# A change to a kernel

A Trainium2 kernel in raw Bass for eight cores. Each change is traced through the code before it is run; then its result is given, and at the end why.

## The inputs

The reference program's inputs, by name, type and shape, before any split over the cores:

~~~text
x: float32 [32, 128, 128]
ctx_1024: float32 [32, 128, 128]
mask_BxSxS2_ik1: int32 [32, 128, 128]
L0_attn_phazor_init_re: float32 [128]
L0_attn_phazor_init_im: float32 [128]
L0_attn_phazor_angle: float32 [128]
L0_attn_ln_minus_ln_phazor_abs: float32 [128]
L0_attn_last_conv_re: float32 [128]
L0_attn_last_conv_im: float32 [128]
L0_attn_ln_phazor_scale: float32 [128]
L0_xattn_Wq: float32 [128, 128]
L0_xattn_bq: float32 [128]
L0_xattn_Wk: float32 [128, 128]
L0_xattn_bk: float32 [128]
L0_xattn_Wv: float32 [128, 128]
L0_xattn_bv: float32 [128]
L0_xattn_Wo: float32 [128, 128]
L0_xattn_bo: float32 [128]
L0_ffn_w_gate: float32 [352, 128]
L0_ffn_w_up: float32 [352, 128]
L0_ffn_w_down: float32 [128, 352]
~~~

## The kernel

This version passes the check below. Parts that the changes do not touch are left out, as marked.

~~~python
from contextlib import ExitStack
import numpy as np
import concourse.bass as bass
from concourse import mybir
F32 = mybir.dt.float32
BF16 = mybir.dt.bfloat16
I32 = mybir.dt.int32
ALU = mybir.AluOpType
ACT = mybir.ActivationFunctionType
AX_X = mybir.AxisListType.X
CORES = 8
P = 128
BATCH = 32
B = BATCH // CORES
S = 128
D = 128
H = 16
DK = D // H
G = 4
NG = H // G
F = 352
NT = -(-F // P)
FT = [(c, min(P, F - c)) for c in range(0, F, P)]
WCOLS = 2 * NT * P + F
BLOCK = 16
NX, NB, NW = D // BLOCK, F // BLOCK, WCOLS // BLOCK
EPS = 1e-5
SCALE = DK ** -0.5
MASKED = -float(2 ** 60)
TINY_SCALE = 1e-12
TURNED = (0, 1, 2)
TIE_DOWN = 1.0 + 2.0 ** -22
MAGIC_UNIT = 2.0 ** 22
LEAST_MAGIC = MAGIC_UNIT * (1.0 + 2.0 ** -7)
TWO_PI = 6.283185307179586
TURN = 6.283185
ROUND = 1.5 * 2.0 ** 23
Q_PARTS = (0, 0, 0, 1, 1, 2)
K_PARTS = (0, 1, 2, 0, 1, 0)
PAIRS = len(Q_PARTS)
Q_GATHERS = ((0, 1), (1, 2), (2, B))
HL = H // 2
TILE = P // 2
MROWS = 2
STEPS = S + 1
PAR = 7
EARLY = PAR + STEPS + P
LATE = 4 * D + 3 + D + H
def build_decoder(nc, x, early, late, ctx, mask, wf, out):
    with ExitStack() as stack:
        def sb(name, shape, dt=F32):
            return stack.enter_context(nc.sbuf_tensor(name, shape, dt))
        def each(name, shape, dt=F32):
            return [sb(f"{name}{b}", shape, dt) for b in range(B)]
        def sem(name):
            return stack.enter_context(nc.semaphore(name))
        bank = [stack.enter_context(nc.psum_tensor(f"bank{i}", [P, 512], F32)) for i in range(8)]
        X = sb("X", [P, B, D])
        EARLY_SB = sb("EARLY_SB", [P, EARLY])
        LATE_SB = sb("LATE_SB", [P, LATE])
        CTXT = sb("CTXT", [P, B * S])
        MI = sb("MI", [P, B * S], I32)
        WF = sb("WF", [P, WCOLS])
        par = EARLY_SB[:, 0:PAR]
        steps = EARLY_SB[:, PAR:PAR + STEPS]
        IF = EARLY_SB[:, PAR + STEPS:EARLY]
        WT = LATE_SB[:, 0:4 * D].rearrange("p (j d) -> p j d", j=4)
        bv = LATE_SB[:, 4 * D + 2:4 * D + 3]
        BO = LATE_SB[:, 4 * D + 3:5 * D + 3]
        heads = LATE_SB[:, 5 * D + 3:LATE]
        IB = sb("IB", [P, P], BF16)
        minus_IB = sb("minus_IB", [P, P], BF16)
        SEL = sb("SEL", [P, H], BF16)
        neg_half = sb("neg_half", [P, 1])
        warm = sb("warm", [P, 2])
        filler = sb("filler", [P, 4 * P], BF16)
        col = sb("col", [P, 7])
        ang = sb("ang", [P, 2, STEPS])
        rnd = sb("rnd", [P, 2, STEPS])
        wave = sb("wave", [P, 2, STEPS])
        mag = sb("mag", [P, S])
        GC = sb("GC", [P, 4])
        AB = sb("AB", [P, 2, S])
        ab_tmp = sb("ab_tmp", [P, 2, S])
        DECAY = sb("DECAY", [P, 2, S])
        carry_tmp = sb("carry_tmp", [P, S])
        carry_sum = sb("carry_sum", [P, S])
        carry = sb("carry", [P, S])
        ST1, ST2, ST3 = (each(f"ST{i}_", [P, 6]) for i in (1, 2, 3))
        MV1, MV2, MV3 = (each(f"MV{i}_", [P, 2]) for i in (1, 2, 3))
        VE1, VE2, VE3 = (each(f"VE{i}_", [P, 1]) for i in (1, 2, 3))
        RS1, RS2, RS3 = (each(f"RS{i}_", [P, 1]) for i in (1, 2, 3))
        XN1 = each("XN1_", [P, D])
        U = each("U", [P, 2, S])
        W = each("W", [P, 2, S])
        M = each("M", [P, 2, S])
        X1 = each("X1_", [P, D])
        X1B = each("X1B", [P, D])
        XN2 = each("XN2_", [P, D])
        XT = each("XT", [P, S])
        QPARTS = sb("QPARTS", [P, 3, B * S], BF16)
        KPARTS = sb("KPARTS", [P, 3, B * S], BF16)
        QS = sb("QS", [P, HL, B * S], BF16)
        KS = sb("KS", [P, HL, B * S], BF16)
        BQK = sb("BQK", [P, 2])
# ... lines 106 to 111 stand in the diff
        PT = [[[sb(f"PT{i}_{r}{e}", [P, G * S]) for e in range(2)] for r in range(2)] for i in range(2)]
        OT = each("OT", [P, 2 * S])
        RZ = each("RZ", [P, H])
        ON = each("ON", [P, D])
        ONT = each("ONT", [P, S])
        X2 = each("X2_", [P, D])
        XC = each("XC", [P, D])
        XQ = each("XQ", [P, D])
        XQT = each("XQT", [P, S])
        SG = each("SG", [P, F])
        GG = each("GG", [P, F])
        HH = each("HH", [P, F])
        HQ = each("HQ", [P, F])
        HQT = each("HQT", [P, NT, S])
        OUT = each("OUT", [P, D])
        WFQ = sb("WFQ", [P, WCOLS])
        WGU = sb("WGU", [P, 2, F])
        WD = sb("WD", [P, NT, D])
        class Fp4:
            def __init__(self, name, width):
                n = width // BLOCK
                self.n = n
                self.max, self.nudged, self.minus_scale, self.inv = (
                    sb(f"{name}_{part}", [P, n]) for part in ("max", "nudged", "minus_scale", "inv"))
                self.norm, self.sum = (sb(f"{name}_{part}", [P, width]) for part in ("norm", "sum"))
                self.grid = self.norm
                self.magic = sb(f"{name}_magic", [P, width], BF16)
        q_w = Fp4("q_w", WCOLS)
        q_x = [Fp4(f"q_x{b}", D) for b in range(B)]
        q_h = [Fp4(f"q_h{b}", F) for b in range(B)]
        x_in = [sem(f"x_in{i}") for i in range(3)]
        early_in, late_in, ctx_in, mask_in, wf_in = (
            sem(f"{n}_in") for n in ("early", "late", "ctx", "mask", "wf"))
        pool_const, filler_ready = sem("pool_const"), sem("filler_ready")
        vz_clear, vz_ones = sem("vz_clear"), sem("vz_ones")
        ib_ready, sel_ready = sem("ib_ready"), sem("sel_ready")
        turn_steps, decay_steps, forward_steps, carry_steps = (
            sem(f"{n}_steps") for n in ("turn", "decay", "forward", "carry"))
        gate_steps, ni_ready = sem("gate_steps"), sem("ni_ready")
        warmed = sem("warmed")
        act_table = sem("act_table")
        ab_ready, carry_ready = sem("ab_ready"), sem("carry_ready")
        stat1, mv1, ve1, rs1, xn1_ready = (sem(n) for n in ("stat1", "mv1", "ve1", "rs1", "xn1_ready"))
        stat2, mv2, ve2, rs2, xn2_ready = (sem(n) for n in ("stat2", "mv2", "ve2", "rs2", "xn2_ready"))
        stat3, mv3, ve3, rs3 = (sem(n) for n in ("stat3", "mv3", "ve3", "rs3"))
        xc_ready = [sem(f"xc_ready{b}") for b in range(B)]
        xn1T_done, u_ready, w_ready, m_ready = (sem(n) for n in ("xn1T_done", "u_ready", "w_ready", "m_ready"))
        x1_done, x1_ready, x1b_ready = sem("x1_done"), sem("x1_ready"), sem("x1b_ready")
        xT_done, xt_ready = sem("xT_done"), sem("xt_ready")
        k_done, v_done, q_done = sem("k_done"), sem("v_done"), sem("q_done")
        kp1_ready, kp2_ready, kp3_ready = (sem(f"k{n}_ready") for n in ("p1", "p2", "p3"))
# ... lines 163 to 169 stand in the diff
        qs_in = [sem(f"qs_in{n}") for n in range(len(Q_GATHERS))]
        qs_in_pool = sem("qs_in_pool")
        s_done, max_done, m1_ready, m2_ready = (sem(n) for n in ("s_done", "max_done", "m1_ready", "m2_ready"))
        mT_done, mt_ready = sem("mT_done"), sem("mt_ready")
        st_done, exp_done, pv_done, ot_ready, oT_done = (
            sem(n) for n in ("st_done", "exp_done", "pv_done", "ot_ready", "oT_done"))
        rz_ready, on_ready, onT_done, ont_ready = (sem(n) for n in ("rz_ready", "on_ready", "onT_done", "ont_ready"))
        x2_done, x2_ready = sem("x2_done"), sem("x2_ready")
        w_max, w_nudged, w_scale, w_inv, w_norm, w_abs, w_magic, w_sum, w_grid, wfq_ready = (
            sem(f"w_{n}") for n in ("max", "nudged", "scale", "inv", "norm", "abs", "magic", "sum", "grid", "q_ready"))
        wT_done, wgu_ready, wd_ready = sem("wT_done"), sem("wgu_ready"), sem("wd_ready")
        x_scaled, h_scaled = ([sem(f"{n}_scaled{b}") for b in range(B)] for n in "xh")
        x_stage = [sem(f"x_stage{b}") for b in range(B)]
        h_stage = [sem(f"h_stage{b}") for b in range(B)]
        xq_ready, hq_ready = ([sem(f"{n}q_ready{b}") for b in range(B)] for n in "xh")
        xqT_done, xqt_ready = sem("xqT_done"), sem("xqt_ready")
        gate_done = sem("gate_done")
        gu_done, sg_ready, gg_ready, hh_ready = sem("gu_done"), sem("sg_ready"), sem("gg_ready"), sem("hh_ready")
        hT_done, hqt_ready = sem("hT_done"), sem("hqt_ready")
        down_done, out_ready = sem("down_done"), sem("out_ready")
        last_hqt_ready, last_out_ready = sem("last_hqt_ready"), sem("last_out_ready")
        out_stored = sem("out_stored")
# ... lines 192 to 197 stand in the diff
        gate_ps, xqT_ps = ([bank[i][:, c] for i in (5, 5, 5, 3)] for c in (slice(0, F), slice(F, F + S)))
        up_ps = [bank[i][:, 0:F] for i in (6, 6, 6, 1)]
        hT_ps = [[bank[i][:, c:c + S] for i, c in at] for at in
                 [((7, 0), (7, S), (7, 2 * S))] * (B - 1) + [((0, 0), (0, S), (1, 0))]]
        down_ps = [bank[7][:, NT * S:NT * S + D]] * (B - 1) + [bank[6][:, 0:D]]
        def row(b):
            return slice(b * S, (b + 1) * S)
        bq, bk = BQK[:, 0:1], BQK[:, 1:2]
        def half(e):
            return slice(e * TILE, (e + 1) * TILE)
        def blocks(a):
            return a.rearrange("p (n e) -> p n e", e=BLOCK)
        def spread(a, n):
            return a.unsqueeze(2).broadcast_to([P, n, BLOCK])
        block = stack.enter_context(nc.Block())
        @block.sync
        def _(sp):
            def load(dst, src, arrived):
                sp.dma_start(dst, src).then_inc(arrived, 16)
            def gather_k(c):
                part = K_PARTS[c]
                sp.wait_ge(ks_clear, 1)
                sp.wait_ge((kp1_ready, kp2_ready, kp3_ready)[part], 1)
                sp.dma_start(KS[c:P:DK, :, :], KPARTS[:, part, :]).then_inc(ks_in, 16)
            def gather_q(n, c):
                part, (first, end) = Q_PARTS[c], Q_GATHERS[n]
                cols = slice(first * S, end * S)
                sp.wait_ge(qs_clear, 1)
                sp.wait_ge((qp1_ready, qp2_ready, qp3_ready)[part], end)
                sp.dma_start(QS[c:P:DK, :, cols], QPARTS[:, part, cols]).then_inc(qs_in[n], 16)
            def store(b):
                if b < B - 1:
                    sp.wait_ge(out_ready, b + 1)
                else:
# ... lines 232 to 268 left out
        def _(pool):
# ... lines 270 to 275 left out
            def mask_bias(b):
                pool.wait_ge(mask_in, 16)
                pool.tensor_scalar(MB[:, row(b)], MI[:, row(b)], 0.0, MASKED, ALU.is_equal, ALU.mult)\
                    .then_inc(mb_ready, 1)
# ... lines 280 to 297 left out
            def gather_q0(c):
# ... lines 299 to 301 left out
                pool.dma_start(QS[c:P:DK, :, row(0)], QPARTS[:, part, row(0)]).then_inc(qs_in_pool, 16)
# ... lines 303 to 309 left out
            def weights(j, step):
                c0, c1 = parts[j]
                w, n0, n1 = slice(c0, c1), c0 // BLOCK, c1 // BLOCK
# ... lines 313 to 328 left out
                                       ALU.mult).then_inc(wfq_ready, 1)
            def divide(q, stage, src):
                pool.wait_ge(stage, 3)
                pool.tensor_tensor(blocks(q.norm[:]), blocks(src[:]), spread(q.inv[:], q.n), ALU.mult)\
                    .then_inc(stage, 1)
            def rescale(q, stage, scaled, dst, dst_ready):
                pool.wait_ge(stage, 7)
                pool.wait_ge(scaled, 1)
                pool.tensor_tensor(blocks(dst[:]), blocks(q.grid[:]), spread(q.minus_scale[:], q.n), ALU.mult)\
                    .then_inc(dst_ready, 1)
            def divide_x(b):
                divide(q_x[b], x_stage[b], XC[b])
            def rescale_x(b):
                rescale(q_x[b], x_stage[b], x_scaled[b], XQ[b], xq_ready[b])
            def divide_h(b):
                divide(q_h[b], h_stage[b], HH[b])
            def rescale_h(b):
                rescale(q_h[b], h_stage[b], h_scaled[b], HQ[b], hq_ready[b])
            pool.wait_ge(pool_const, 2)
            clear_v(0)
            clear_v(1)
            clear_q()
            clear_m()
            power1(0)
            power1(1)
            carry_decay()
            power1(2)
            power1(3)
            power2(0)
            power2(1)
            gather_q0(2)
            gather_q0(4)
            ones_v()
            mask_bias(0)
            power2(2)
            power2(3)
            mask_bias(1)
            weights(0, 0)
            weights(1, 0)
            weights(0, 1)
            weights(2, 0)
            mask_bias(2)
            bias_o(0)
            bias_o(1)
            weights(1, 1)
            weights(2, 1)
            mask_bias(3)
            weights(0, 2)
            weights(0, 3)
            power3(0)
            weights(1, 2)
            weights(1, 3)
            weights(2, 2)
            weights(2, 3)
            bias_o(2)
            bias_o(3)
            power3(1)
            power3(2)
            divide_h(0)
            power3(3)
            divide_h(1)
            rescale_h(0)
            divide_h(2)
            rescale_h(1)
            rescale_h(2)
        @block.scalar
        def _(act):
            def preload():
                act.wait_ge(pool_const, 2)
                act.activation(warm[:, 1:2], warm[:, 0:1], ACT.Exp).then_inc(warmed, 1)
            def decay():
                act.wait_ge(early_in, 16)
                act.activation(col[:, 0:1], par[:, 5:6], ACT.Exp).then_inc(act_table, 1)
            def decay_powers():
                act.wait_ge(decay_steps, 1)
                act.activation(col[:, 2:3], col[:, 1:2], ACT.Exp).then_inc(act_table, 1)
                act.activation(mag[:], steps[:, 1:STEPS], ACT.Exp, scale=col[:, 1:2]).then_inc(act_table, 1)
            def sines():
                act.wait_ge(turn_steps, 7)
                act.activation(wave[:], ang[:], ACT.Sin, scale=TURN).then_inc(act_table, 1)
            def reload():
                act.wait_ge(warmed, 1)
                act.activation(warm[:, 1:2], warm[:, 0:1], ACT.Exp).then_inc(warmed, 1)
            def identity():
                act.activation(IB[:], IF, ACT.Identity).then_inc(ib_ready, 1)
            def minus_identity():
                act.activation(minus_IB[:], IF, ACT.Identity, scale=-1.0).then_inc(ni_ready, 1)
            def first_x():
                act.dma_start(X[:, 0:1, :], x[:, 0:1, :]).then_inc(x_in[0], 16)
            def forward_terms():
                act.wait_ge(act_table, 4)
                act.wait_ge(gate_steps, 2)
                act.activation(ab_tmp[:], wave[:, :, 0:S], ACT.Identity, scale=GC[:, 1:2]).then_inc(forward_steps, 1)
            def carry_sin():
                act.wait_ge(act_table, 4)
                act.wait_ge(gate_steps, 2)
                act.activation(carry_tmp[:], wave[:, 1, 1:STEPS], ACT.Identity, scale=GC[:, 3:4])\
                    .then_inc(carry_steps, 1)
            def order_wq():
                act.wait_ge(late_in, 16)
                act.activation(WQ[:].rearrange("p (e c) -> p e c", e=2),
                               WT[:, 0, :].rearrange("p (c e) -> p e c", e=2), ACT.Identity).then_inc(wq_ready, 1)
            def take_bias():
                act.wait_ge(bias_done, 1)
                act.activation(BQK[:], bias_ps, ACT.Identity).then_inc(bias_ready, 1)
            def keys():
                act.wait_ge(k_done, 1)
                act.wait_ge(bias_ready, 1)
                act.activation(KPARTS[:, 0, :], k_ps, ACT.Identity, bias=bk).then_inc(kp1_ready, 1)
            def values():
                act.wait_ge(v_done, 1)
                act.wait_ge(vz_ones, 2)
                v = v_ps.rearrange("p (r e d) -> p r e d", e=2, d=DK)
                vz = VZ[:].rearrange("p b (r e) c -> p (b r) e c", e=2)
                for e in range(2):
                    act.activation(vz[:, :, e, DK * e:DK * (e + 1)], v[:, :, e, :], ACT.Identity).then_inc(v_ready, 1)
            def selector():
                act.wait_ge(late_in, 16)
                act.activation(SEL[:], heads, ACT.Identity).then_inc(sel_ready, 1)
            def keys_second():
                act.wait_ge(k_less, 1)
                act.activation(KPARTS[:, 1, :], k_ps, ACT.Identity, bias=bk).then_inc(kp2_ready, 1)
            def keys_third():
                act.wait_ge(k_less, 2)
                act.activation(KPARTS[:, 2, :], k_ps, ACT.Identity, bias=bk).then_inc(kp3_ready, 1)
            def take_x1(b):
                act.wait_ge(stat2, b + 1)
                act.activation(X1[b][:], x1_ps, ACT.Identity).then_inc(x1_ready, 1)
            def take_xT(b):
                act.wait_ge(xT_done, b + 1)
                act.activation(XT[b][:], xT_ps, ACT.Identity).then_inc(xt_ready, 1)
            def take_q(b):
                act.wait_ge(q_done, b + 1)
                act.activation(QPARTS[:, 0, row(b)], q_ps, ACT.Identity, bias=bq).then_inc(qp1_ready, 1)
            def second_q(b):
                act.wait_ge(q_less, 2 * b + 1)
                act.activation(QPARTS[:, 1, row(b)], q_ps, ACT.Identity, bias=bq).then_inc(qp2_ready, 1)
            def third_q(b):
                act.wait_ge(q_less, 2 * b + 2)
                act.activation(QPARTS[:, 2, row(b)], q_ps, ACT.Identity, bias=bq).then_inc(qp3_ready, 1)
            def take_weights():
                act.wait_ge(wT_done, 1)
                act.activation(WGU[:, 0, :], gate_ps[0], ACT.Identity).then_inc(wgu_ready, 1)
                act.activation(WGU[:, 1, :], up_ps[0], ACT.Identity).then_inc(wgu_ready, 1)
# ... lines 473 to 478 stand in the diff
            def exps(b, r, e):
                act.wait_ge(st_done, 2 * b + r + 1)
                if b >= 2:
                    act.wait_ge(pv_done, b - 1)
                act.activation(PT[b % 2][r][e][:], bank[2 + e][:], ACT.Exp, scale=SCALE).then_inc(exp_done, 1)
            def take_o(b):
                act.wait_ge(pv_done, b + 1)
                act.activation(OT[b][:], pv_ps, ACT.Identity).then_inc(ot_ready, 1)
            def take_on(b):
                act.wait_ge(onT_done, b + 1)
                act.activation(ONT[b][:], onT_ps, ACT.Identity, bias=bv).then_inc(ont_ready, 1)
            def take_x2(b):
                act.wait_ge(stat3, b + 1)
                act.activation(X2[b][:], x2_ps, ACT.Identity).then_inc(x2_ready, 1)
            def turned(b):
                act.wait_ge(mv3, b + 1)
                act.wait_ge(x2_ready, b + 1)
                act.activation(XC[b][:], X2[b][:], ACT.Identity, bias=MV3[b][:, 0:1], scale=-1.0)\
                    .then_inc(xc_ready[b], 1)
            def take_xq(b):
                act.wait_ge(xqT_done, b + 1)
                act.activation(XQT[b][:], xqT_ps[b], ACT.Identity).then_inc(xqt_ready, 1)
            def gate(b):
                act.wait_ge(gate_done, b + 1)
                act.activation(SG[b][:], gate_ps[b], ACT.Tanh, scale=0.5).then_inc(sg_ready, 1)
            def absolute_x(b):
                act.wait_ge(x_stage[b], 4)
                act.activation(q_x[b].magic[:], q_x[b].norm[:], ACT.Abs, scale=MAGIC_UNIT).then_inc(x_stage[b], 1)
            def absolute_h(b):
                act.wait_ge(h_stage[b], 4)
                act.activation(q_h[b].magic[:], q_h[b].norm[:], ACT.Abs, scale=MAGIC_UNIT).then_inc(h_stage[b], 1)
            def weights_abs(j):
                w = slice(j * NT * P, min((j + 1) * NT * P, WCOLS))
                act.wait_ge(w_norm, j + 1)
                act.activation(q_w.magic[:, w], q_w.norm[:, w], ACT.Abs, scale=MAGIC_UNIT).then_inc(w_abs, 1)
            def take_h(b):
                act.wait_ge(hT_done, b + 1)
                i = 7 if b < B - 1 else 0
                act.activation(HQT[b][:, 0:NT - 1, :], bank[i][:, 0:(NT - 1) * S], ACT.Identity).then_inc(hqt_ready, 1)
                rows = FT[-1][1]
                if b < B - 1:
                    act.activation(HQT[b][0:rows, NT - 1, :], hT_ps[b][NT - 1][0:rows, :], ACT.Identity)\
                        .then_inc(hqt_ready, 1)
            def take_out(b):
                act.wait_ge(down_done, b + 1)
                act.activation(OUT[b][:], down_ps[b], ACT.Identity).then_inc(out_ready, 1)
            first_x()
            decay()
            minus_identity()
            identity()
            decay_powers()
            sines()
            carry_sin()
            forward_terms()
            preload()
            order_wq()
            take_bias()
            keys()
            take_x1(0)
            keys_second()
# ... lines 539 to 549 stand in the diff
            selector()
# ... lines 551 to 560 stand in the diff
            weights_abs(1)
            take_mT(0)
            third_q(3)
            exps(0, 0, 0)
            exps(0, 0, 1)
            exps(0, 1, 0)
            exps(0, 1, 1)
            take_mT(1)
            weights_abs(2)
            take_o(0)
            exps(1, 0, 0)
            exps(1, 0, 1)
            take_on(0)
            exps(1, 1, 0)
            take_x2(0)
            exps(1, 1, 1)
            take_mT(2)
            take_o(1)
            turned(0)
            exps(2, 0, 0)
            exps(2, 0, 1)
            take_on(1)
            exps(2, 1, 0)
            exps(2, 1, 1)
            take_x2(1)
            turned(1)
            take_weights()
            take_mT(3)
            absolute_x(0)
            take_o(2)
            exps(3, 0, 0)
            exps(3, 0, 1)
            take_xq(0)
            absolute_x(1)
            take_on(2)
# ... lines 596 to 624 left out
        def _(dve):
# ... lines 626 to 649 left out
            def decays():
                dve.wait_ge(act_table, 2)
                dve.tensor_scalar(DECAY[:], steps[:, 0:S].unsqueeze(1).broadcast_to([P, 2, S]), 1.0, col[:, 2:3],
# ... lines 653 to 703 left out
            def turn_back(b):
                dve.wait_ge(xn1T_done, b + 1)
                dve.wait_ge(act_table, 4)
                dve.tensor_tensor(U[b][:], xn1T_ps.unsqueeze(1).broadcast_to([P, 2, S]), wave[:, :, 0:S],
# ... lines 708 to 731 left out
            def weights_magic(j):
                w = slice(j * NT * P, min((j + 1) * NT * P, WCOLS))
# ... lines 734 to 739 left out
            def maxima(b, r, e):
                dve.wait_ge(s_done, 2 * b + r + 1)
                dve.tensor_reduce(NM[b][:, e * HL + G * r:e * HL + G * (r + 1)],
                                  bank[e][:].rearrange("p (j k) -> p j k", j=G),
                                  AX_X, ALU.max).then_inc(max_done, 1)
            def max_first(b):
                dve.wait_ge(max_done, NG * (b + 1))
# ... lines 747 to 759 left out
            def normalise(b):
                dve.wait_ge(rz_ready, b + 1)
                dve.tensor_tensor(ON[b][:].rearrange("p (t e d) -> p t e d", e=2, d=DK),
                                  o[:, :, 0:16].rearrange("p t (e d) -> p t e d", e=2),
                                  RZ[b][:].rearrange("p (t e) -> p t e", e=2).unsqueeze(3)
                                  .broadcast_to([P, H // 2, 2, DK]), ALU.mult).then_inc(on_ready, 1)
# ... lines 766 to 774 left out
            def quantise(step, q, stage, src, src_ready, scaled, dst, dst_ready, least):
# ... lines 776 to 798 left out
                else:
                    dve.wait_ge(stage, 7)
                    dve.wait_ge(scaled, 1)
                    dve.tensor_tensor(blocks(dst[:]), blocks(q.grid[:]), spread(q.minus_scale[:], q.n), ALU.mult)\
# ... lines 803 to 1011 left out
        def _(pe):
            def keep_warm(n, when, b=0):
# ... lines 1014 to 1018 left out
                if when == 'scores done':
                    pe.wait_ge(exp_done, NG * B)
                spare = bank[7] if when in ('queries turned', 'weights taken') else bank[2]
# ... lines 1022 to 1030 left out
            def add_carry(b):
# ... lines 1032 to 1035 left out
                pe.matmul(x1_ps, IF, X[:, b, :], start=True, stop=False, skip_group_check=True)
                pe.matmul(x1_ps, carry[:], IF, start=False, stop=False, skip_group_check=True)
            def add_conv(b):
                pe.wait_ge(m_ready, b + 1)
                pe.matmul(x1_ps, M[b][:, 0, :], IF, start=False, stop=False, skip_group_check=True)
                pe.matmul(x1_ps, M[b][:, 1, :], IF, start=False, stop=True, skip_group_check=True)\
                    .then_inc(x1_done, 1)
            def turn_x2(b):
                pe.wait_ge(xn2_ready, b + 1)
                if b >= 1:
                    pe.wait_ge(xt_ready, b)
                pe.transpose(xT_ps, XN2[b][:], IF).then_inc(xT_done, 1)
            def by_half(dst, w, src):
                for e in range(2):
                    mm = pe.matmul(dst[half(e), :], w[:, e:P:2], src, start=True, stop=True)
                return mm
            def order_bias():
                pe.wait_ge(late_in, 16)
                by_half(bias_ps, IF, LATE_SB[:, 4 * D:4 * D + 2]).then_inc(bias_done, 1)
            def project_q(b):
                pe.wait_ge(xt_ready, b + 1)
                pe.wait_ge(bias_ready, 1)
                if b >= 1:
                    pe.wait_ge(qp3_ready, b)
                if b == 0:
                    pe.wait_ge(wq_ready, 1)
                pe.matmul(q_ps, WQ[:], XT[b][:], start=True, stop=True).then_inc(q_done, 1)
            def less_q(b, part):
                pe.wait_ge((qp1_ready, qp2_ready)[part], b + 1)
                pe.matmul(q_ps, minus_IB[:], QPARTS[:, part, row(b)], start=False, stop=True,
                          skip_group_check=True).then_inc(q_less, 1)
            def less_k(part):
                pe.wait_ge((kp1_ready, kp2_ready)[part], 1)
                pe.wait_ge(ni_ready, 1)
                pe.matmul(k_ps, minus_IB[:], KPARTS[:, part, :], start=False, stop=True,
                          skip_group_check=True).then_inc(k_less, 1)
            def project_k():
                pe.wait_ge(late_in, 16)
                pe.wait_ge(ctx_in, 16)
                by_half(k_ps, WT[:, 1, :], CTXT[:]).then_inc(k_done, 1)
            def project_v():
# ... lines 1077 to 1101 stand in the diff
                                       KS[half(e), G * r + j, row(b)],
                                       start=False, stop=(j == G - 1), skip_group_check=True)
                mm.then_inc(s_done, 1)
            def turn_max(b):
                pe.wait_ge(m2_ready, b + 1)
                if b == 0:
                    pe.wait_ge(x1_ready, B)
                if b == B - 1:
# ... lines 1110 to 1121 stand in the diff
                                  QS[half(e), G * r + j, row(b)],
                                  start=False, stop=False, skip_group_check=True)
            def less_max(b, r):
                pe.wait_ge(mt_ready, b + 1)
                if b == 0 and r == 0:
                    pe.wait_ge(sel_ready, 1)
                for j in range(G):
                    l = G * r + j
                    for e in range(2):
                        mm = pe.matmul(bank[2 + e][:, j * S:(j + 1) * S],
                                       SEL[half(e), l:l + 1].broadcast_to([TILE, S]), MT[b][half(e), :],
                                       start=False, stop=(j == G - 1), skip_group_check=True)
                mm.then_inc(st_done, 1)
            def weigh_v(b, r):
                pe.wait_ge(exp_done, NG * b + 2 * r + 2)
                if r == 0 and b == 0:
                    pe.wait_ge(qp3_ready, B)
                elif r == 0:
                    pe.wait_ge(x2_ready, b)
                for e in range(2):
                    for t in range(4):
                        h = 8 * r + 2 * t + e
                        mm = pe.matmul(pv_ps[32 * t:32 * (t + 1), r * S:(r + 1) * S], VZ[:, b, h, :],
                                       PT[b % 2][r][e][:, t * S:(t + 1) * S], start=(e == 0), stop=(e == 1),
                                       skip_group_check=True, tile_position=(0, 32 * t))
                if r == 1:
                    mm.then_inc(pv_done, 1)
            def turn_o(b):
                pe.wait_ge(ot_ready, b + 1)
                for r in range(2):
                    mm = pe.transpose(oT_ps[:, r * S:(r + 1) * S], OT[b][:, r * S:(r + 1) * S], IF)
                mm.then_inc(oT_done, 1)
            def turn_on(b):
                pe.wait_ge(on_ready, b + 1)
                pe.transpose(onT_ps, ON[b][:], IF).then_inc(onT_done, 1)
            def project_o(b):
                pe.wait_ge(x1b_ready, b + 1)
                pe.wait_ge(ont_ready, b + 1)
                pe.matmul(x2_ps, IF, X1B[b][:], start=True, stop=False, skip_group_check=True)
                pe.matmul(x2_ps, ONT[b][:], WT[:, 3, :], start=False, stop=True, skip_group_check=True)\
                    .then_inc(x2_done, 1)
            def turn_weights():
                pe.wait_ge(u_ready, B)
                pe.wait_ge(x1_ready, B)
                pe.wait_ge(xt_ready, B)
                pe.wait_ge(wfq_ready, 3)
                for side, dst in enumerate((gate_ps[0], up_ps[0])):
                    for j, (c, rows) in enumerate(FT):
                        at = (side * NT + j) * P
                        pe.transpose(dst[:, c:c + rows], WFQ[0:rows, at:at + P], IF[0:rows, 0:rows])
                for j, (c, rows) in enumerate(FT):
                    at = 2 * NT * P + c
                    mm = pe.transpose(hT_ps[0][j][0:rows, :], WFQ[:, at:at + rows], IF)
                mm.then_inc(wT_done, 1)
            def turn_xq(b):
# ... lines 1177 to 1182 stand in the diff
                    pe.wait_ge(exp_done, NG * B)
                pe.transpose(xqT_ps[b], XQ[b][:], IF).then_inc(xqT_done, 1)
            def gate_up(b):
                pe.wait_ge(xqt_ready, b + 1)
                pe.wait_ge(wgu_ready, 2)
                if b == B - 1:
                    pe.wait_ge(max_done, NG * B)
                elif b >= 1:
                    pe.wait_ge(hh_ready, b)
                pe.matmul(gate_ps[b], XQT[b][:], WGU[:, 0, :], start=True, stop=True).then_inc(gate_done, 1)
                pe.matmul(up_ps[b], XQT[b][:], WGU[:, 1, :], start=True, stop=True).then_inc(gu_done, 1)
            def turn_h(b):
                pe.wait_ge(hq_ready[b], 1)
                if b == 0:
                    pe.wait_ge(wd_ready, NT)
                elif b < B - 1:
                    pe.wait_ge(out_ready, b)
                else:
                    pe.wait_ge(max_done, NG * B)
                for j, (c, rows) in enumerate(FT):
                    mm = pe.transpose(hT_ps[b][j][0:rows, :], HQ[b][:, c:c + rows], IF)
                mm.then_inc(hT_done, 1)
            def down(b):
                pe.wait_ge(hqt_ready, 2 * (b + 1))
                pe.wait_ge(x2_ready, b + 1)
                pe.matmul(down_ps[b], IF, X2[b][:], start=True, stop=False, skip_group_check=True)
                for j, (c, rows) in enumerate(FT):
                    mm = pe.matmul(down_ps[b], HQT[b][0:rows, j, :], WD[0:rows, j, :], start=False,
                                   stop=(j == NT - 1), skip_group_check=True)
                mm.then_inc(down_done, 1)
            def last_down():
                b = B - 1
                pe.wait_ge(hh_ready, b)
                for j in (2, 0, 1):
                    rows = FT[j][1]
                    if j == 2:
                        pe.wait_ge(last_hqt_ready, 1)
                    else:
                        pe.wait_ge(hqt_ready, 2 * b + 1)
                    mm = pe.matmul(down_ps[b], HQT[b][0:rows, j, :], WD[0:rows, j, :], start=(j == 2),
                                   stop=(j == 1), skip_group_check=True)
                mm.then_inc(down_done, 1)
            keep_warm(11, 'start')
            turn_x(0)
            keep_warm(4, 'start')
            turn_x(1)
            order_bias()
            keep_warm(2, 'start')
            project_k()
            add_carry(0)
            add_conv(0)
            less_k(0)
            turn_x(2)
            project_v()
            add_carry(1)
            less_k(1)
            add_conv(1)
            turn_x2(0)
            keep_warm(2, 'start')
            project_q(0)
            turn_x(3)
            add_carry(2)
            add_conv(2)
            less_q(0, 0)
            keep_warm(2, 'start')
            less_q(0, 1)
            turn_x2(1)
            keep_warm(2, 'start')
            project_q(1)
            add_carry(3)
            less_q(1, 0)
            add_conv(3)
# ... lines 1255 to 1304 stand in the diff
            less_max(3, 0)
            turn_o(2)
            keep_warm(1, 'weights taken')
# ... lines 1308 to 1313 stand in the diff
            gate_up(0)
            weigh_v(3, 0)
            weigh_v(3, 1)
            turn_xq(1)
            keep_warm(1, 'scores done')
            turn_o(3)
            gate_up(1)
            turn_on(3)
            keep_warm(2, 'scores done')
            project_o(3)
            keep_warm(4, 'scores done')
            turn_xq(2)
            keep_warm(2, 'scores done')
            gate_up(2)
            keep_warm(6, 'scores done')
            turn_xq(3)
            keep_warm(2, 'scores done')
            gate_up(3)
            turn_h(0)
            keep_warm(3, 'scores done')
            down(0)
            keep_warm(2, 'scores done')
            turn_h(1)
            keep_warm(3, 'scores done')
            down(1)
            keep_warm(2, 'scores done')
            turn_h(2)
            keep_warm(5, 'scores done')
            turn_h(3)
            down(2)
            last_down()
def kernel(x, ctx_1024, mask_BxSxS2_ik1, L0_attn_phazor_init_re, L0_attn_phazor_init_im, L0_attn_phazor_angle,
           L0_attn_ln_minus_ln_phazor_abs, L0_attn_last_conv_re, L0_attn_last_conv_im, L0_attn_ln_phazor_scale,
           L0_xattn_Wq, L0_xattn_bq, L0_xattn_Wk, L0_xattn_bk, L0_xattn_Wv, L0_xattn_bv, L0_xattn_Wo, L0_xattn_bo,
# ... lines 1348 to 1377 left out
    for c in range(CORES):
        rows = slice(c * B, (c + 1) * B)
# ... lines 1380 to 1391 left out
~~~

## The check

Each version is built for the chip and then run in the instruction-level simulator with its race detector on. The run must end, and the outputs must be finite and agree with the reference within bounds. A version can fail by a data race, a semaphore race, a deadlock, NaN or inf, wrong values, a read of memory that it has not written, or a refusal by the build. The simulator fills memory that was never written with NaN and refuses most reads of bytes that still belong to an earlier tile.

## Change 1, to the kernel above

~~~diff
--- before.py
+++ after.py
@@ -106,6 +106,7 @@
         WQ = sb("WQ", [P, D])
         VZ = sb("VZ", [P, B, H, 32])
         MB = sb("MB", [P, B * S], BF16)
+        MBT = sb("MBT", [P, B * S], BF16)
         NM = each("NM", [P, H])
         MS = sb("MS", [P, B, 2, G, H], BF16)
         MT = each("MT", [P, S], BF16)
@@ -163,7 +164,8 @@
         qp1_ready, qp2_ready, qp3_ready = (sem(f"q{n}_ready") for n in ("p1", "p2", "p3"))
         k_less, q_less = sem("k_less"), sem("q_less")
         v_ready = sem("v_ready")
-        mb_ready = sem("mb_ready")
+        mb_ready, mbT_done, mbt_ready = sem("mb_ready"), sem("mbT_done"), sem("mbt_ready")
+        far_done, farT_done = sem("far_done"), sem("farT_done")
         ks_in = sem("ks_in")
         ks_clear, qs_clear, ms_clear = sem("ks_clear"), sem("qs_clear"), sem("ms_clear")
         bias_done, bias_ready, wq_ready = sem("bias_done"), sem("bias_ready"), sem("wq_ready")
@@ -192,6 +194,7 @@
         k_ps, v_ps = bank[0][:], bank[1][:]
         q_ps, bias_ps = bank[4][:, 0:S], bank[4][:, S:S + 2]
         xn1T_ps, x1_ps, xT_ps = bank[5][:, 0:S], bank[6][:, 0:D], bank[7][:, 0:S]
+        mbT_ps = bank[5][:, 384:384 + S // 2].bitcast(BF16)
         mT_ps = bank[6][:, 384:384 + S // 2].bitcast(BF16)
         pv_ps, oT_ps = bank[4][:, 0:2 * S], bank[4][:, 2 * S:4 * S]
         onT_ps, x2_ps = bank[4][:, 0:S], bank[4][:, S:2 * S]
@@ -473,6 +476,9 @@
                 for j, (c, rows) in enumerate(FT):
                     act.activation(WD[0:rows, j, :], hT_ps[0][j][0:rows, :], ACT.Identity)\
                         .then_inc(wd_ready, 1)
+            def take_mask(b):
+                act.wait_ge(mbT_done, b + 1)
+                act.activation(MBT[:, row(b)], mbT_ps, ACT.Identity).then_inc(mbt_ready, 1)
             def take_mT(b):
                 act.wait_ge(mT_done, b + 1)
                 act.activation(MT[b][:], mT_ps, ACT.Identity).then_inc(mt_ready, 1)
@@ -539,11 +545,13 @@
             keys_third()
             take_xT(0)
             take_x1(1)
+            take_mask(0)
             take_q(0)
             second_q(0)
             third_q(0)
             take_xT(1)
             take_x1(2)
+            take_mask(1)
             take_q(1)
             values()
             second_q(1)
@@ -551,10 +559,12 @@
             take_x1(3)
             third_q(1)
             take_xT(2)
+            take_mask(2)
             take_q(2)
             second_q(2)
             take_xT(3)
             third_q(2)
+            take_mask(3)
             take_q(3)
             weights_abs(0)
             second_q(3)
@@ -1077,25 +1087,51 @@
                 for b in range(B):
                     mm = pe.matmul(v_ps[:, row(b)], CTXT[:, row(b)], WT[:, 2, :], start=True, stop=True)
                 mm.then_inc(v_done, 1)
-            def scores(b, r):
+            def turn_mask(b):
+                pe.wait_ge(mb_ready, b + 1)
+                pe.wait_ge(ib_ready, 1)
+                if b >= 1:
+                    pe.wait_ge(mbt_ready, b)
+                pe.transpose(mbT_ps, MB[:, row(b)], IB[:]).then_inc(mbT_done, 1)
+            def add_mask(dst, m, b, g, first):
+                return pe.matmul(dst[:].rearrange("p (j s) -> p j s", j=G)[:, :, half(g)], m[half(g), row(b)],
+                                 IB[half(g), half(g)].unsqueeze(1).broadcast_to([TILE, G, TILE]),
+                                 start=first, stop=False, skip_group_check=True)
+            def far_mask(b, r):
                 n = 2 * b + r
                 if n == 0:
                     pe.wait_ge(kp3_ready, 1)
                     pe.wait_ge(v_ready, 2)
+                if r == 0:
+                    pe.wait_ge(mbt_ready, b + 1)
+                for e in range(2):
+                    if n >= 1:
+                        pe.wait_ge(max_done, 2 * n - 1 + e)
+                    mm = add_mask(bank[e], MBT, b, 1 - e, True)
+                mm.then_inc(far_done, 1)
+            def far_mask_T(b, r):
+                n = 2 * b + r
+                if n == 0:
                     pe.wait_ge(ib_ready, 1)
-                    pe.wait_ge(ks_in, 16 * PAIRS)
                 if r == 0:
                     pe.wait_ge(mb_ready, b + 1)
+                for e in range(2):
+                    if n >= 1:
+                        pe.wait_ge(exp_done, 2 * n - 1 + e)
+                    mm = add_mask(bank[2 + e], MB, b, 1 - e, True)
+                mm.then_inc(farT_done, 1)
+            def scores(b, r):
+                n = 2 * b + r
+                if n == 0:
+                    pe.wait_ge(ks_in, 16 * PAIRS)
                 for i, (first, _) in enumerate(Q_GATHERS):
                     if r == 0 and b == first:
                         pe.wait_ge(qs_in[i], 16 * (PAIRS if i else PAIRS - 2))
                 if n == 0:
                     pe.wait_ge(qs_in_pool, 16 * 2)
+                pe.wait_ge(far_done, n + 1)
                 for e in range(2):
-                    if n >= 1:
-                        pe.wait_ge(max_done, 2 * n - 1 + e)
-                    pe.matmul(bank[e][:], IB[:], MB[:, row(b)].unsqueeze(1).broadcast_to([P, G, S]),
-                              start=True, stop=False, skip_group_check=True)
+                    add_mask(bank[e], MBT, b, e, False)
                 for j in range(G):
                     for e in range(2):
                         mm = pe.matmul(bank[e][:, j * S:(j + 1) * S], QS[half(e), G * r + j, row(b)],
@@ -1110,12 +1146,9 @@
                     pe.wait_ge(wgu_ready, 2)
                 pe.transpose(mT_ps, MS[:, b].rearrange("p e m h -> p (e m h)"), IB[:]).then_inc(mT_done, 1)
             def scores_T(b, r):
-                n = 2 * b + r
+                pe.wait_ge(farT_done, 2 * b + r + 1)
                 for e in range(2):
-                    if n >= 1:
-                        pe.wait_ge(exp_done, 2 * n - 1 + e)
-                    pe.matmul(bank[2 + e][:], MB[:, row(b)], IB[:].unsqueeze(1).broadcast_to([P, G, S]),
-                              start=True, stop=False, skip_group_check=True)
+                    add_mask(bank[2 + e], MB, b, e, False)
                 for j in range(G):
                     for e in range(2):
                         pe.matmul(bank[2 + e][:, j * S:(j + 1) * S], KS[half(e), G * r + j, row(b)],
@@ -1177,6 +1210,7 @@
                 pe.wait_ge(xq_ready[b], 1)
                 if b == 0:
                     pe.wait_ge(wgu_ready, 1)
+                    pe.wait_ge(mbt_ready, B)
                 elif b < B - 1:
                     pe.wait_ge(gg_ready, b)
                 else:
@@ -1255,50 +1289,69 @@
             keep_warm(1, 'start')
             less_q(1, 1)
             turn_x2(2)
+            turn_mask(0)
+            far_mask(0, 0)
             scores(0, 0)
             project_q(2)
             keep_warm(2, 'start')
             less_q(2, 0)
             turn_x2(3)
             less_q(2, 1)
+            far_mask(0, 1)
             scores(0, 1)
             project_q(3)
+            far_mask_T(0, 0)
             scores_T(0, 0)
             less_q(3, 0)
+            turn_mask(1)
+            far_mask(1, 0)
             scores(1, 0)
             less_q(3, 1)
             turn_max(0)
             keep_warm(2, 'queries turned', 4)
             less_max(0, 0)
+            far_mask(1, 1)
             scores(1, 1)
+            far_mask_T(0, 1)
             scores_T(0, 1)
             less_max(0, 1)
             weigh_v(0, 0)
             turn_max(1)
+            turn_mask(2)
+            far_mask(2, 0)
             scores(2, 0)
             weigh_v(0, 1)
+            far_mask_T(1, 0)
             scores_T(1, 0)
             less_max(1, 0)
             turn_o(0)
+            far_mask(2, 1)
             scores(2, 1)
             turn_on(0)
+            far_mask_T(1, 1)
             scores_T(1, 1)
             less_max(1, 1)
             project_o(0)
             turn_max(2)
+            turn_mask(3)
+            far_mask(3, 0)
             scores(3, 0)
             weigh_v(1, 0)
             weigh_v(1, 1)
+            far_mask_T(2, 0)
             scores_T(2, 0)
             less_max(2, 0)
             turn_o(1)
+            far_mask(3, 1)
             scores(3, 1)
             turn_on(1)
+            far_mask_T(2, 1)
             scores_T(2, 1)
             less_max(2, 1)
             project_o(1)
             turn_weights()
             weigh_v(2, 0)
+            far_mask_T(3, 0)
             scores_T(3, 0)
             turn_max(3)
             weigh_v(2, 1)
@@ -1308,6 +1361,7 @@
             turn_xq(0)
             keep_warm(1, 'weights taken')
             turn_on(2)
+            far_mask_T(3, 1)
             scores_T(3, 1)
             less_max(3, 1)
             project_o(2)
~~~

### Trace

1. Hunks in order.
- SBUF: new `MBT` [P, B*S] BF16, 1024 bytes per partition.
- Semaphores: `mbT_done`, `mbt_ready`, `far_done`, `farT_done`.
- PSUM: `mbT_ps` = `bank[5][:, 384:448]` bitcast to BF16, 128 columns.
- ACT: `take_mask(b)` copies `mbT_ps` to `MBT`.
- ACT order: `take_mask(0)` after `take_x1(1)`, `take_mask(1)` after `take_x1(2)`, `take_mask(2)` after `take_xT(2)`, `take_mask(3)` after `third_q(2)`.
- PE: `turn_mask`, `add_mask`, `far_mask`, `far_mask_T`; `scores` and `scores_T` (banks 0 to 3) lose the full mask matmul and gain `add_mask(..., e, False)`.
- `turn_xq(0)` gains a wait on `mbt_ready` 4.
- PE order: `turn_mask(0)` after `turn_x2(2)`, `turn_mask(1)` after `less_q(3, 0)`, `turn_mask(2)` after `turn_max(1)`, `turn_mask(3)` after `turn_max(2)`; a far call precedes each scores call.

2. Operands. `pe.transpose(mbT_ps, MB[:, row(b)], IB[:])` takes a BF16 input of 128x128 and writes BF16 into 256 bytes at column 384, a 4-byte boundary and unit step, so each pair fills an aligned word, the form the Trainium skill's PSUM page says lands correctly. `bank[5]` stays below 2 KiB (columns 384 to 447). ACT reads BF16 PSUM, which is legal. `add_mask` has stationary `m[half(g), row(b)]`, K=64 and M=128, and moving `IB[half(g), half(g)]` broadcast to 4x64 = 256 columns; the output is [P, 4, 64], strided within one bank. Shapes agree.

3. Do the accumulation bits hold? For e=0, `far_mask` writes columns 64..127 of each j in bank 0 with `start=True`, clearing the bank's bits. `scores` then adds mask columns 0..63 with `start=False`; their bits are clear, so they overwrite. The score matmuls with `start=False` find every bit set and add. Value check: output [q, k] of bank e for k in half g is the sum over k' of MBT[k', q]*I[k', k], which is MB[q, k]. For `scores_T`, MB[q', k]*I[q', q] gives MB[q, k] transposed, as wanted. Values close.

4. Do two row tiles meet in one bank? `far_mask` for bank e uses rows `half(1 - e)`, while the near mask and scores use `half(e)`. Different row tiles of one tiling mode may not write one bank and quadrant together. `pe.wait_ge(far_done, n + 1)` and `pe.wait_ge(farT_done, 2 * b + r + 1)` stand between them. The increment sits on the e=1 matmul, and matmuls complete in order. Counts: `far_mask(0, 0)` gives 1 and `scores(0, 0)` asks 1; (1,1) gives 4 and asks 4; (3,1) gives 8 and asks 8. The transposed calls run (0,0), (0,1), (1,0), ... in the same order. This closes.

5. Are the old readers of banks 0 to 3 released? `far_mask` keeps `max_done >= 2 * n - 1 + e`: for n=1, 1 and 2; for n=7, 13 and 14. `far_mask_T` keeps the same form on `exp_done`. At n=0, banks 0 and 1 are covered by `kp3_ready` 1 and `v_ready` 2, both moved into `far_mask`.

6. Is bank 5 free for `turn_mask(0)`? DVE reads `xn1T_ps` in `turn_back`. PE has run `add_conv(3)` first, which waits `m_ready` 4. The lines from U to M on DVE are left out, but M carries the names downstream of U. For later trips `mbt_ready >= b` releases ACT's read. `turn_weights` overwrites bank 5 after `far_mask(3, 0)`, which waited `mbt_ready` 4.

7. Question: can ACT pass `take_mask(0)` when it comes? Its queue reads `take_x1(1)`, `take_mask(0)`, `take_q(0)`. `take_mask(0)` does `act.wait_ge(mbT_done, 1)`. The one increment of `mbT_done` is `pe.transpose(mbT_ps, ...).then_inc(mbT_done, 1)`, in `turn_mask`. Its first call is behind `turn_x2(2)`.

8. What must PE pass before that call? The printed order is `project_q(0)`, `turn_x(3)`, `add_carry(2)`, `add_conv(2)`, `less_q(0, 0)`, `less_q(0, 1)`, `turn_x2(1)`, `project_q(1)`, `less_q(1, 0)`, `less_q(1, 1)`, `turn_x2(2)`, `turn_mask(0)`. `less_q(0, 0)` does `pe.wait_ge((qp1_ready, qp2_ready)[part], b + 1)`, that is `qp1_ready >= 1`. The printed increment is in `take_q(0)`, `act.activation(QPARTS[:, 0, row(b)], q_ps, ...).then_inc(qp1_ready, 1)`, which sits directly after `take_mask(0)` on ACT.

9. Run it. `mbT_done` = 0 and `qp1_ready` = 0. ACT stops at `mbT_done >= 1`. PE stops no later than `less_q(0, 0)`, at `qp1_ready >= 1`. Both waits are in-order on their own streams, so neither engine steps past. Could another engine lift one? No printed Pool or SP line increments either semaphore. Some DVE lines are left out, but `qp1_ready` tracks the BF16 copy that `take_q` makes, and `mbT_done` is new, with all its uses in the diff. Nothing breaks the cycle.

10. Is it the only such pair? `take_mask(1)` precedes `take_q(1)` on ACT, while `turn_mask(1)` stands after `less_q(1, 0)`, which needs `take_q(1)`, so the shape repeats. `take_mask(2)` precedes `take_q(2)`, while `turn_mask(2)` is after `less_q(2, 0)`, the same again. `take_mask(3)` before `take_q(3)` against `turn_mask(3)` after `less_q(3, 0)` is a fourth.

11. Weighing. Operands, accumulation bits, row-tile waits and bank 5 turned up no fault. The ring ACT `take_mask(0)` to PE `turn_mask(0)`, behind `less_q(0, 0)`, to ACT `take_q(0)` exists on every schedule, because both orders are fixed program order. It is met before the first mask transpose or any scores matmul. The forecast is a deadlock: ACT waits on `mbT_done` and PE on `qp1_ready`.

Verdict before the run: it deadlocks (chance of passing: 2 in 100).

### Result

The version deadlocked.

~~~text
DeadlockException: Deadlock detected!
simulate(): machine quiescent with 21 timeline(s) still parked — deadlock:
  core 0 I-160: parked on SemWait { wait: SyncWait { sync_type: semaphore, id: 157, ant_name: Some("qp1_ready"), wait_mode: sem_ge_imm, wait_value: Some(1), wait_reg: None }, receive_overhead_ns: 8 }
  core 0 I-279: parked on SemWait { wait: SyncWait { sync_type: semaphore, id: 164, ant_name: Some("mbT_done"), wait_mode: sem_ge_imm, wait_value: Some(1), wait_reg: None }, receive_overhead_ns: 8 }
  core 0 I-595: parked on SemWait { wait: SyncWait { sync_type: semaphore, id: 132, ant_name: Some("rs2"), wait_mode: sem_ge_imm, wait_value: Some(3), wait_reg: None }, receive_overhead_ns: 11 }
  core 0 I-79: parked on SemWait { wait: SyncWait { sync_type: semaphore, id: 157, ant_name: Some("qp1_ready"), wait_mode: sem_ge_imm, wait_value: Some(1), wait_reg: None }, receive_overhead_ns: 0 }
[cut]
~~~

## Trying a fix

Steps 7 to 10 hold. `mbT_done` 1 is ACT's wait in `take_mask(0)`; `qp1_ready` 1 is what PE's `less_q(0, 0)` waits for too, with `take_q(0)` behind ACT's wait. The message is cut. A repair must put each `take_mask` after what PE needs before its `turn_mask`, yet before what waits on later PE work.

~~~diff
--- before.py
+++ after.py
@@ -546,5 +546,4 @@
             take_xT(0)
             take_x1(1)
-            take_mask(0)
             take_q(0)
             second_q(0)
@@ -552,5 +551,4 @@
             take_xT(1)
             take_x1(2)
-            take_mask(1)
             take_q(1)
             values()
@@ -560,11 +558,11 @@
             third_q(1)
             take_xT(2)
-            take_mask(2)
+            take_mask(0)
             take_q(2)
             second_q(2)
             take_xT(3)
             third_q(2)
-            take_mask(3)
             take_q(3)
+            take_mask(1)
             weights_abs(0)
             second_q(3)
@@ -577,4 +575,5 @@
             exps(0, 1, 1)
             take_mT(1)
+            take_mask(2)
             weights_abs(2)
             take_o(0)
@@ -586,4 +585,5 @@
             exps(1, 1, 1)
             take_mT(2)
+            take_mask(3)
             take_o(1)
             turned(0)
~~~

`take_mask(0)` now follows `take_xT(2)`, whose transpose directly precedes `turn_mask(0)`, and precedes `take_q(2)`. The second follows `take_q(3)`, which frees `less_q(3, 0)`; the last two follow `take_mT(1)` and `take_mT(2)` and precede `take_o(0)` and `take_o(1)`. All counts keep their order. The risks are left-out DVE waits, and bank 5 or row-tile faults that the early deadlock hid; neither shows in the printed lines, so a pass is likely. Chance of passing: 86 in 100.

The patched version passed the check.

The run bears out that the ring is gone and that the four moves together pass; none was tested alone, and the patched version was not run on a chip. It cures the fault and keeps the change whole. ACT now holds `weights_abs(0)` behind `take_mask(1)`. Calling `turn_mask(0)` earlier on PE would not by itself be a sure cure: it waits `mb_ready` 1, and on Pool `mask_bias(0)` stands behind `gather_q0(2)`, which reads the `QPARTS` columns that `take_q(0)` writes; the waits of `gather_q0` are left out, so this is inferred. "Steps 7 to 10 hold" is too wide: step 8's order leaves out `add_carry(3)` and `add_conv(3)`.

## Why change 1 failed

The rule comes from the code: each engine's stream passes its waits in order, so a wait must not stand ahead of an increment that its own producer's stream needs first. Before the change, PE's `scores` took the mask from `MB` and waited `mb_ready` from Pool, so no mask count passed through ACT. A chip would hang too (not run): the Trainium skill's page on debugging hangs lists an unsatisfiable set of semaphore waits as a cause.

The trace in hindsight. The real cause was reached; steps 7 and 9 decided it, with step 8's wait in `less_q(0, 0)`. Step 8 is false in one place: "`project_q(1)`, `less_q(1, 0)`, `less_q(1, 1)`, `turn_x2(2)`" is given as the printed order, but `add_carry(3)` stands before `less_q(1, 0)` and `add_conv(3)` after it; step 6 relied on that `add_conv(3)`. The ring is unaffected. Step 6 partly rested on left-out DVE lines between U and M, and step 9 on unseen lines not raising `qp1_ready`; the parked waits bear out step 9 only. Step 10's three later inversions are right, and the patched version has none of them. The failing run never reached a mask transpose; the patched version ran the same transposes and mask matmuls, in the same PE order, and passed, so steps 2 to 6 met no fault that the check reports.

To carry over. When a change inserts a producer on one engine's stream and its consumer on another's, list what each stream must pass before the new call, and check that the consumer does not stand ahead of an increment which the producer's stream waits for first.
